# A change to a kernel

A Trainium2 kernel in Tile for eight cores. Each change is traced through the code before it is run; then its result is given, and at the end why.

## The inputs

From the reference program:

~~~python
kernel_name = 'mk_xattn_ffn_d1_seqx_r2_e051df'
~~~

The reference program's inputs, by name, type and shape, before any split over the cores:

~~~text
x: bfloat16 [8, 512, 512]
ctx_1024: bfloat16 [8, 512, 512]
L0_xattn_Wq: bfloat16 [512, 512]
L0_xattn_bq: bfloat16 [512]
L0_xattn_Wk: bfloat16 [512, 512]
L0_xattn_bk: bfloat16 [512]
L0_xattn_Wv: bfloat16 [512, 512]
L0_xattn_bv: bfloat16 [512]
L0_xattn_Wo: bfloat16 [512, 512]
L0_xattn_bo: bfloat16 [512]
L0_ffn_U1: bfloat16 [512, 128]
L0_ffn_V1: bfloat16 [128, 2048]
L0_ffn_b1: bfloat16 [2048]
L0_ffn_U2: bfloat16 [2048, 128]
L0_ffn_V2: bfloat16 [128, 512]
L0_ffn_b2: bfloat16 [512]
~~~

## The kernel

This version passes the check below.

~~~python
import math
import concourse.bass as bass
import concourse.tile as tile
from concourse import mybir
from concourse.libnrt import PhysicalAddress, logical_to_physical_core_id
from concourse.masks import make_identity
from concourse.replica_groups import get_dma_mask_from_physical
BF = mybir.dt.bfloat16
F32 = mybir.dt.float32
ALU = mybir.AluOpType
ACTF = mybir.ActivationFunctionType
POOL = mybir.EngineType.Pool
SP = mybir.EngineType.SP
ENGINES = {
    mybir.EngineType.PE, mybir.EngineType.Activation, mybir.EngineType.DVE, mybir.EngineType.Pool, mybir.EngineType.SP,
}
EPS = 1e-5
MOST = 1e30
def input_shard_spec():
    return {
        "x": (("core_a", "core_b", "hbm"), None, None),
        "ctx_1024": (("core_a", "core_b", "hbm"), None, None),
    }
def _phys(arm, rank):
    return logical_to_physical_core_id(arm.logical - arm.logical % 8 + rank, arm.node_id_4)
def kernel(tc, ins, outs):
    nc = tc.nc
    x, ctx = ins["x"], ins["ctx_1024"]
    Wq, bq = ins["L0_xattn_Wq"], ins["L0_xattn_bq"]
    Wk, bk = ins["L0_xattn_Wk"], ins["L0_xattn_bk"]
    Wv, bv = ins["L0_xattn_Wv"], ins["L0_xattn_bv"]
    Wo, bo = ins["L0_xattn_Wo"], ins["L0_xattn_bo"]
    U1, V1, b1 = ins["L0_ffn_U1"], ins["L0_ffn_V1"], ins["L0_ffn_b1"]
    U2, V2, b2 = ins["L0_ffn_U2"], ins["L0_ffn_V2"], ins["L0_ffn_b2"]
    out = outs[0]
    scale = 1.0 / math.sqrt(32.0)
    with (
        tc.sbuf_pool(name="const", bufs=1) as cp,
        tc.sbuf_pool(name="work", bufs=3) as wp,
        tc.psum_pool(name="ps", bufs=3) as psm,
    ):
        ctxT = cp.tile([128, 4, 512], BF, name="ctxT")
        wkT = cp.tile([128, 4, 512], BF, name="wkT")
        wqT = cp.tile([128, 4, 512], BF, name="wqT")
        wvT = cp.tile([128, 4, 512], BF, name="wvT")
        woT = cp.tile([128, 4, 512], BF, name="woT")
        xs = cp.tile([128, 4, 512], BF, name="xs")
        brow = cp.tile([8, 128], BF, name="brow")
        b1row = cp.tile([16, 128], BF, name="b1row")
        b1p = cp.tile([128, 128], BF, name="b1p")
        ind = cp.tile([128, 4, 4, 128], BF, name="ind")
        bvb = cp.tile([128, 512], BF, name="bvb")
        bob = cp.tile([128, 512], BF, name="bob")
        b2b = cp.tile([128, 512], BF, name="b2b")
        u1 = cp.tile([128, 4, 128], BF, name="u1")
        v1 = cp.tile([128, 2048], BF, name="v1")
        u2 = cp.tile([128, 16, 128], BF, name="u2")
        v2 = cp.tile([128, 512], BF, name="v2")
        ident = cp.tile([128, 128], BF, name="ident")
        mhalf = cp.tile([128, 4], F32, name="mhalf")
        zero = cp.tile([128, 512], BF, name="zero")
        junk = cp.tile([128, 8], F32, name="junk")
        vext = cp.tile([128, 4, 16, 33], BF, name="vext")
        bcol = cp.tile([128, 24], F32, name="bcol")
        xn = cp.tile([128, 4, 512], BF, name="xn")
        xnT = cp.tile([128, 4, 512], BF, name="xnT")
        mv = cp.tile([128, 4, 2], F32, name="mv")
        rstd = cp.tile([128, 4], F32, name="rstd")
        st = cp.tile([128, 4, 6], F32, name="st")
        KT = cp.tile([128, 4, 512], BF, name="KT")
        PA = cp.tile([128, 4, 3 * 512], BF, name="PA")
        PB = cp.tile([128, 4, 7 * 512], BF, name="PB")
        QT = cp.tile([128, 4, 512], BF, name="QT")
        xb = cp.tile([128, 4, 512], F32, name="xb")
        attnT = cp.tile([128, 4, 512], BF, name="attnT")
        res = cp.tile([128, 4, 512], BF, name="res")
        rl = cp.tile([128, 2, 4, 8, 1], F32, name="rl")
        x1 = cp.tile([128, 4, 512], BF, name="x1")
        u1c = cp.tile([128, 4, 128], BF, name="u1c")
        u1m = cp.tile([128, 128], BF, name="u1m")
        mean = cp.tile([128, 128], BF, name="mean")
        x1b = cp.tile([128, 4, 512], F32, name="x1b")
        xn2 = cp.tile([128, 4, 512], BF, name="xn2")
        xn2T = cp.tile([128, 4, 4, 128], BF, name="xn2T")
        mv2 = cp.tile([128, 4, 2], F32, name="mv2")
        st2 = cp.tile([128, 4, 6], F32, name="st2")
        rs2 = cp.tile([128, 4], F32, name="rs2")
        P1 = cp.tile([128, 512], BF, name="P1")
        HT = cp.tile([128, 16, 512], BF, name="HT")
        Q2 = cp.tile([128, 512], BF, name="Q2")
        okm = cp.tile([128, 64], F32, name="okm")
        okb = cp.tile([128, 1], BF, name="okb")
        ones = cp.tile([128, 1], BF, name="ones")
        flag = cp.tile([1, 16], F32, name="flag")
        flags = cp.tile([1, 8, 16], F32, name="flags")
        fsum = cp.tile([1, 1], F32, name="fsum")
        fint = cp.tile([1, 1], mybir.dt.int32, name="fint")
        recv = [cp.tile([128, 7, 512], BF, name=f"recv{i}") for i in range(4)]
        def bcast(v):
            return v.rearrange("(o d) -> o d", o=1).broadcast_to([128, 512])
        def transposed(dst, src, lo, hi, eng=nc.sync):
            eng.dma_start_transpose(out=dst[:, :, lo:hi], in_=src[lo:hi, :])
        sched = tc.manual_schedule(engines=ENGINES)
        sched.__enter__()
        nc.vector.memset(b1p[:], 0.0)
        xr = x[0].rearrange("(a p) d -> p a d", p=128)
        nc.sync.dma_start(out=xs[:, 0:2], in_=xr[:, 0:2])
        nc.vector.memset(junk[:], 0.0)
        nc.vector.memset(zero[:], 0.0)
        nc.scalar.activation(out=junk[:], in_=junk[:], func=ACTF.Exp, scale=1.0)
        transposed(ctxT, ctx[0], 0, 256)
        make_identity(nc, ident[:])
        nc.gpsimd.memset(mhalf[:], -0.5)
        nc.gpsimd.memset(mean[:], 1.0 / 512.0)
        nc.gpsimd.memset(ones[:], 1.0)
        nc.gpsimd.memset(vext[:, :, :, 32:33], 1.0)
        transposed(wkT, Wk, 0, 256)
        transposed(wqT, Wq, 0, 256)
        nc.scalar.activation(out=junk[0:8, :], in_=xs[0:8, 0, 0:8], func=ACTF.Identity, scale=1.0)
        nc.scalar.dma_start(out=brow[0:4, :], in_=bq.rearrange("(a b) -> a b", b=128))
        nc.scalar.dma_start(out=brow[4:8, :], in_=bk.rearrange("(a b) -> a b", b=128))
        nc.scalar.dma_start(out=xs[:, 2:4], in_=xr[:, 2:4])
        transposed(wkT, Wk, 256, 512)
        transposed(wqT, Wq, 256, 512)
        transposed(ctxT, ctx[0], 256, 512)
        transposed(wvT, Wv, 0, 512)
        nc.sync.dma_start(out=bvb[:], in_=bcast(bv))
        transposed(woT, Wo, 0, 512)
        nc.sync.dma_start(out=b1row[:], in_=b1.rearrange("(a b) -> a b", b=128))
        nc.sync.dma_start(out=b1p[0:16, :], in_=b1.rearrange("(a b) -> a b", b=128))
        nc.sync.dma_start(out=bob[:], in_=bcast(bo))
        nc.sync.dma_start(out=u1[:], in_=U1.rearrange("(a p) r -> p a r", p=128))
        nc.sync.dma_start(out=v1[:], in_=V1[:, :])
        nc.sync.dma_start(out=u2[:], in_=U2.rearrange("(a p) r -> p a r", p=128))
        nc.sync.dma_start(out=v2[:], in_=V2[:, :])
        nc.sync.dma_start(out=b2b[:], in_=bcast(b2))
        nc.gpsimd.memset(ind[:], 0.0)
        for _ in range(11):
            w = psm.tile([128, 512], F32, name="warm", tag="m")
            nc.tensor.matmul(w[:], lhsT=zero[:, 0:128], rhs=zero[:], start=True, stop=True)
        def bn1(a):
            nc.vector.bn_stats(out=st[:, a, :], in_=xs[:, a, :])
        def ln1(h):
            bn1(2 * h)
            bn1(2 * h + 1)
            var1(h)
            pow1(h)
        def var1(h):
            a2 = slice(2 * h, 2 * h + 2)
            for a in (2 * h, 2 * h + 1):
                nc.vector.bn_aggr(out=mv[:, a, :], in_=st[:, a, :])
            nc.vector.tensor_scalar(out=rstd[:, a2], in0=mv[:, a2, 1], scalar1=EPS, scalar2=None, op0=ALU.add)
        def pow1(h):
            a2 = slice(2 * h, 2 * h + 2)
            nc.gpsimd.tensor_tensor(out=rstd[:, a2], in0=rstd[:, a2], in1=mhalf[:, 0:2], op=ALU.pow)
        def ln1_apply(a):
            nc.vector.tensor_scalar(
                out=xn[:, a, :], in0=xs[:, a, :], scalar1=mv[:, a, 0:1], scalar2=rstd[:, a : a + 1],
                op0=ALU.subtract, op1=ALU.mult,
            )
        def x_transpose(a):
            xT_e(a, xT_m(a))
        def xT_m(a):
            pt = psm.tile([128, 4, 128], BF, name="ptx", tag="m")
            for d in range(4):
                nc.tensor.transpose(pt[:, d, :], xn[:, a, d * 128 : (d + 1) * 128], ident[:])
            return pt
        def xT_e(a, pt, copy=nc.vector.tensor_copy):
            copy(out=xnT[:, :, a * 128 : (a + 1) * 128], in_=pt[:])
        def proj(g, h, wT, src, dst, bofs, eng):
            if eng == "first":
                p = pool["ob"].tile([128, 512], F32, name="pp", tag="ob")[:, 0:256]
            else:
                p = psm.tile([128, 256], F32, name="pp", tag="m")
            cols = slice(h * 256, h * 256 + 256)
            for d in range(4):
                nc.tensor.matmul(
                    p[:], lhsT=wT[:, d, g * 128 : (g + 1) * 128], rhs=src[:, d, cols], start=(d == 0), stop=(d == 3)
                )
            if eng in ("first", "later"):
                return p
            evac(p, g, h, dst, bofs, eng)
        def evac(p, g, h, dst, bofs, eng):
            cols = slice(h * 256, h * 256 + 256)
            bias = bcol[:, bofs + g : bofs + g + 1]
            if eng == "act":
                nc.scalar.activation(out=dst[:, g, cols], in_=p[:], func=ACTF.Identity, bias=bias, scale=1.0)
            else:
                nc.vector.tensor_scalar(out=dst[:, g, cols], in0=p[:], scalar1=bias, scalar2=None, op0=ALU.add)
        def bias_cols(rows, lo, n):
            bias_e(bias_m(rows, n), lo, n)
        def bias_m(rows, n):
            pt = psm.tile([128, n], BF, name="ptb", tag="m")
            nc.tensor.transpose(pt[:], rows[:], ident[0:n, 0:n])
            return pt
        def bias_e(pt, lo, n):
            nc.vector.tensor_copy(out=bcol[:, lo : lo + n], in_=pt[:])
        def K(g, h, eng="dve"):
            return proj(g, h, wkT, ctxT, KT, 4, eng)
        def Q(g, h, eng="dve"):
            return proj(g, h, wqT, xnT, QT, 0, eng)
        def V(kb):
            VE(kb, VM(kb))
        def VM(kb):
            p = psm.tile([128, 16, 32], F32, name="pv", tag="m")
            for d in range(4):
                nc.tensor.matmul(
                    p[:], lhsT=ctxT[:, d, kb * 128 : (kb + 1) * 128], rhs=wvT[:, d, :], start=(d == 0), stop=(d == 3)
                )
            return p
        def VE(kb, p):
            nc.vector.tensor_tensor(
                out=vext[:, kb, :, 0:32], in0=p[:], in1=bvb[:].rearrange("p (h e) -> p h e", e=32), op=ALU.add
            )
        po = [None] * 4
        pool = {"m": psm}
        def O(i, ds):
            q = slice(i * 128, (i + 1) * 128)
            if ds[0] == 0:
                po[i] = pool["o3" if i == 3 else "m"].tile(
                    [128, 512], F32, name="po", tag="ob" if i == 3 else "m"
                )
            for d in ds:
                nc.tensor.matmul(po[i][:], lhsT=attnT[:, d, q], rhs=woT[:, d, :], start=(d == 0), stop=(d == 3))
        def res1(i):
            nc.vector.tensor_tensor(out=x1[:, i, :], in0=po[i][:], in1=xb[:, i, :], op=ALU.add)
        def bn2(i):
            nc.vector.bn_stats(out=st2[:, i, :], in_=x1[:, i, :])
        def rstd2(i):
            var2(i)
            pow2(i)
        def var2(i):
            nc.vector.bn_aggr(out=mv2[:, i, :], in_=st2[:, i, :])
            r = rs2[:, i : i + 1]
            nc.vector.tensor_scalar(out=r, in0=mv2[:, i, 1:2], scalar1=EPS, scalar2=None, op0=ALU.add)
        def pow2(i):
            r = rs2[:, i : i + 1]
            nc.gpsimd.tensor_tensor(out=r, in0=r, in1=mhalf[:, 0:1], op=ALU.pow)
        def center_m():
            p = psm.tile([128, 128], F32, name="pm", tag="m")
            for d in range(4):
                nc.tensor.matmul(p[:], lhsT=mean[:], rhs=u1[:, d, :], start=(d == 0), stop=(d == 3))
            return p
        def center_e(p):
            nc.vector.tensor_copy(out=u1m[:], in_=p[:])
        def center_p():
            nc.gpsimd.tensor_tensor(
                out=u1c[:], in0=u1[:], in1=u1m[:].rearrange("p (o r) -> p o r", o=1).broadcast_to([128, 4, 128]),
                op=ALU.subtract,
            )
        def ln2(i):
            bn2(i)
            rstd2(i)
        def add_b2(i, eng=nc.gpsimd):
            eng.tensor_tensor(out=x1b[:, i, :], in0=x1[:, i, :], in1=b2b[:], op=ALU.add)
        def add_bo(a):
            nc.gpsimd.tensor_tensor(out=xb[:, a, :], in0=xs[:, a, :], in1=bob[:], op=ALU.add)
        def up_t(i):
            up_te(i, up_tm(i))
        def up_tm(i):
            tp = psm.tile([128, 4, 128], BF, name="tpx", tag="m")
            for d in range(4):
                nc.tensor.transpose(tp[:, d, :], x1[:, i, d * 128 : (d + 1) * 128], ident[:])
            return tp
        def up_te(i, tp, copy=nc.vector.tensor_copy):
            copy(out=xn2T[:, i], in_=tp[:])
        def up_td(i):
            nc.sync.dma_start_transpose(out=xn2T[:, i], in_=x1[:, i, :])
        def up(i):
            pu = up_a(i)
            up_pe(i, up_pm(pu, up_s(i, pu)))
        def up_a(i):
            pu = psm.tile([128, 2, 128], F32, name="pu", tag="m")
            for d in range(4):
                nc.tensor.matmul(pu[:, 0], lhsT=xn2T[:, i, d, :], rhs=u1c[:, d, :], start=(d == 0), stop=(d == 3))
            return pu
        def up_s(i, pu):
            a = wp.tile([128, 128], BF, name="ua")
            nc.vector.tensor_scalar(out=a[:], in0=pu[:, 0], scalar1=rs2[:, i : i + 1], scalar2=None, op0=ALU.mult)
            return a
        def up_pm(pu, a):
            nc.tensor.matmul(pu[:, 1], lhsT=a[:], rhs=ident[:], start=True, stop=True)
            return pu
        def up_pe(i, pu, copy=nc.vector.tensor_copy):
            copy(out=P1[:, i * 128 : (i + 1) * 128], in_=pu[:, 1])
        def hidden(i, cs, mode="f"):
            for f4 in cs:
                gelu(i, f4, hid_m(i, f4, mode), mode)
        def hid_m(i, f4, mode):
            c = slice(i * 128, (i + 1) * 128)
            ph = pool["h"].tile([128, 4, 128], F32, name="ph", tag="h")
            if mode == "f":
                nc.tensor.matmul(ph[:], lhsT=b1p[:], rhs=ind[:, f4], start=True, stop=False)
            for f in range(4):
                ft = f4 * 4 + f
                nc.tensor.matmul(
                    ph[:, f, :], lhsT=v1[:, ft * 128 : (ft + 1) * 128], rhs=P1[:, c],
                    start=mode != "f", stop=(f == 3 or mode != "f"),
                )
            return ph
        def hid_d(i, f4, ph):
            hs = wp.tile([128, 4, 128], F32, name="hs")
            b = bcol[:, 8 + 4 * f4 : 12 + 4 * f4].rearrange("p (f o) -> p f o", o=1).broadcast_to([128, 4, 128])
            nc.vector.tensor_tensor(out=hs[:], in0=ph[:], in1=b, op=ALU.add)
            return hs
        def gelu(i, f4, h, mode):
            c = slice(i * 128, (i + 1) * 128)
            if mode != "b":
                nc.scalar.activation(
                    out=HT[:, f4 * 4 : f4 * 4 + 4, c], in_=h[:], func=ACTF.Gelu_apprx_tanh, scale=1.0
                )
                return
            for f in range(4):
                ft = f4 * 4 + f
                nc.scalar.activation(
                    out=HT[:, ft, c], in_=h[:, f, :], func=ACTF.Gelu_apprx_tanh,
                    bias=bcol[:, 8 + ft : 9 + ft], scale=1.0,
                )
        def down(i):
            pq = None
            for f4 in range(4):
                pq = down_m(i, f4, pq)
            down_e(i, pq)
        def down_m(i, f4, pq):
            c = slice(i * 128, (i + 1) * 128)
            if f4 == 0:
                pq = psm.tile([128, 128], F32, name="pq", tag="m")
            for ft in range(4 * f4, 4 * f4 + 4):
                nc.tensor.matmul(pq[:], lhsT=u2[:, ft, :], rhs=HT[:, ft, c], start=(ft == 0), stop=(ft == 15))
            return pq
        def down_e(i, pq, copy=nc.vector.tensor_copy):
            copy(out=Q2[:, i * 128 : (i + 1) * 128], in_=pq[:])
        def fin(i):
            fin_add(i, fin_mm(i))
        def fin_mm(i):
            py = psm.tile([128, 512], F32, name="py", tag="m")
            nc.tensor.matmul(py[:], lhsT=Q2[:, i * 128 : (i + 1) * 128], rhs=v2[:], start=True, stop=True)
            return py
        def fin_add(i, py):
            nc.vector.tensor_tensor(out=res[:, i, :], in0=py[:], in1=x1b[:, i, :], op=ALU.add)
        def health_a():
            r = rl[:].rearrange("p a g c e -> p (a g c e)")
            nc.vector.tensor_scalar(out=okm[:], in0=r, scalar1=1.0 / MOST, scalar2=None, op0=ALU.is_ge)
            nc.vector.scalar_tensor_tensor(
                out=okm[:], in0=r, scalar=MOST, in1=okm[:], op0=ALU.is_le, op1=ALU.mult
            )
            with nc.allow_low_precision("counts up to 64 are exact in bf16"):
                nc.vector.reduce_sum(out=okb[:], in_=okm[:], axis=mybir.AxisListType.X)
        def health_m():
            p = psm.tile([1, 1], F32, name="pk", tag="m")
            nc.tensor.matmul(p[:], lhsT=okb[:], rhs=ones[:], start=True, stop=True)
            return p
        def health_e(p):
            nc.vector.tensor_scalar(
                out=flag[:], in0=p[:].broadcast_to([1, 16]), scalar1=-1.0, scalar2=8192.0, op0=ALU.mult, op1=ALU.add
            )
        rounds = {
            0: [[(0, 0), (0, 1), (1, 1)], [(1, 0), (2, 0)], [(2, 1), (3, 1), (3, 0)]],
            1: [
                [(0, 2), (0, 0)], [(0, 3), (1, 3), (0, 1)], [(1, 2), (1, 0)], [(2, 2), (1, 1)],
                [(2, 3), (3, 3), (2, 0)], [(3, 2), (2, 1)], [(3, 0), (3, 1)],
            ],
        }
        place = {}
        for h, rs in rounds.items():
            for n, segs in enumerate(rs):
                o = n * 512
                for g, kb in segs:
                    q0 = max(kb * 128, h * 256)
                    place[h, g, kb] = (o, q0)
                    o += (h + 1) * 256 - q0
                assert o == (n + 1) * 512
        groups = [list(range(8))]
        def gather(cc, sems, pieces=range(4)):
            for arm in tc.SwitchCoreId([POOL, SP], n=256):
                me = arm.logical % 8
                root = PhysicalAddress.from_phys(_phys(arm, 0), arm.node_id_4)
                if me == 0:
                    inc = sum(
                        bin(get_dma_mask_from_physical(_phys(arm, r), arm.pa.phys)).count("1") for r in range(1, 8)
                    )
                    def own(i):
                        rows = slice(i * 128, (i + 1) * 128)
                        nc.sync.dma_start(out=out[0, rows, :], in_=res[:, i, :])
                    def theirs(i):
                        rows = slice(i * 128, (i + 1) * 128)
                        if len(sems) == 4:
                            cc.wait_inc(sems[i], inc, acquire=[recv[i][:]])
                        nc.sync.dma_start(out=out[1:8, rows, :].rearrange("r p d -> p r d"), in_=recv[i][:])
                    if pieces[0] == 0:
                        cc.wait_entry_barrier(synchronizes=[r[:] for r in recv])
                        own(0)
                    if len(sems) == 1:
                        cc.wait_inc(sems[0], 4 * inc, acquire=[r[:] for r in recv])
                    for i in pieces:
                        if i > 0:
                            own(i)
                            theirs(i - 1)
                    if pieces[-1] == 3:
                        theirs(3)
                else:
                    for i in pieces:
                        cc.remote_dma(
                            recv[i][:, me - 1, :], res[:, i, :], remote_sem=sems[i % len(sems)],
                            pid=root.pnc, routing_id=root.rid,
                            dma_engine_mask=get_dma_mask_from_physical(arm.pa.phys, root.phys),
                        )
        with (
            tc.psum_pool(name="po", bufs=1) as pso,
        ):
            pool["ob"] = pool["o3"] = pso
            sc = {}
            A, B = (0, 1), (2, 3)
            def SM(h, n, js):
                hi = 256 * (h + 1)
                for half in (A, B):
                    if half[0] in js:
                        t = pool["s"].tile([128, 2, 512], F32, name=f"s{half[0]}", tag=f"s{half[0]}")
                        sc.update({half[0]: t[:, 0], half[1]: t[:, 1], half: t[:]})
                for g, kb in rounds[h][n]:
                    o, q0 = place[h, g, kb]
                    o -= n * 512
                    for j in js:
                        nc.tensor.matmul(
                            sc[j][:, o : o + hi - q0],
                            lhsT=KT[32 * j : 32 * j + 32, g, kb * 128 : (kb + 1) * 128],
                            rhs=QT[32 * j : 32 * j + 32, g, q0:hi],
                            start=True, stop=True,
                        )
            def EX(h, n, js):
                P = PB if h else PA
                nc.scalar.activation(
                    out=P[:, js[0] : js[0] + 2, n * 512 : n * 512 + 512], in_=sc[js], func=ACTF.Exp, scale=scale
                )
            def diags(h, n):
                return [place[h, g, kb][0] for g, kb in rounds[h][n] if place[h, g, kb][1] == kb * 128]
            def sel(h, diag):
                P = PB if h else PA
                while diag:
                    lo = diag.pop(0)
                    w = 1
                    while diag and diag[0] == lo + w * 128:
                        diag.pop(0)
                        w += 1
                    d = P[:, :, lo : lo + w * 128].rearrange("p j (w q) -> p j w q", q=128)
                    nc.gpsimd.affine_select(
                        out=d, in_=d, pattern=[[0, 4], [0, w], [1, 128]], base=0, channel_multiplier=-1,
                        compare_op=ALU.is_ge, fill=0.0,
                    )
            def AV(g, h):
                return AVe(g, h, AVm(g, h))
            def AVm(g, h, js=(0, 1, 2, 3), ob=None):
                if ob is None:
                    ob = pso.tile([128, 512], F32, name="ob", tag="ob")
                P = PB if h else PA
                for b in range(2):
                    q = h * 256 + b * 128
                    at = []
                    for kb in range(2 * h + b + 1):
                        o, q0 = place[h, g, kb]
                        at.append((kb, o + q - q0))
                    for j in js:
                        c = (b * 4 + j) * 33
                        for n, (kb, o) in enumerate(at):
                            nc.tensor.matmul(
                                ob[:, c : c + 33], lhsT=P[:, j, o : o + 128], rhs=vext[:, kb, 4 * g + j, :],
                                start=(n == 0), stop=(n == len(at) - 1),
                            )
                return ob
            def AVe(g, h, ob):
                a = wp.tile([128, 8, 32], BF, name="at")
                o3 = ob[:, 0:264].rearrange("p (h e) -> p h e", e=33)
                r = rl[:, h, g]
                nc.vector.reciprocal(out=r, in_=o3[:, :, 32:33])
                nc.vector.tensor_tensor(out=a[:], in0=o3[:, :, 0:32], in1=r.broadcast_to([128, 8, 32]), op=ALU.mult)
                return a
            def Td(g, h, a):
                nc.sync.dma_start_transpose(
                    out=attnT[:, g, h * 256 : h * 256 + 256].rearrange("p (b q) -> p b q", b=2),
                    in_=a[:].rearrange("p h e -> p (h e)"),
                )
            def Tm(g, h, a):
                if g == 3:
                    tp = pool["o3"].tile([128, 2, 128], BF, name="tpa", tag="ob")
                else:
                    tp = psm.tile([128, 2, 128], BF, name="tpa", tag="m")
                af = a[:].rearrange("p (b h) e -> p b (h e)", b=2)
                for b in range(2):
                    nc.tensor.transpose(tp[:, b, :], af[:, b, :], ident[:])
                return tp
            def Te(g, h, tp, copy):
                copy(
                    out=attnT[:, g, h * 256 : h * 256 + 256].rearrange("p (b q) -> p b q", b=2), in_=tp[:]
                )
            with tc.psum_pool(name="pscore", bufs=1) as pss:
                pool["s"] = pss
                ln1(0)
                nc.gpsimd.affine_select(
                    out=ind[:], in_=ind[:], pattern=[[-4, 4], [-1, 4], [0, 128]], base=0, channel_multiplier=1,
                    compare_op=ALU.not_equal, fill=1.0,
                )
                ln1_apply(0)
                ln1_apply(1)
                k00 = K(0, 0, "first")
                l0 = xT_m(0)
                l1 = xT_m(1)
                xT_e(0, l0, nc.vector.tensor_copy)
                bqt = bias_m(brow, 8)
                bias_e(bqt, 0, 8)
                xT_e(1, l1, nc.scalar.copy)
                k10 = K(1, 0, "later")
                evac(k00, 0, 0, KT, 4, "dve")
                q10 = Q(1, 0, "later")
                q00 = Q(0, 0, "later")
                evac(k10, 1, 0, KT, 4, "dve")
                evac(q10, 1, 0, QT, 0, "act")
                evac(q00, 0, 0, QT, 0, "act")
                bn1(2)
                k20 = K(2, 0, "later")
                SM(0, 0, A + B)
                bn1(3)
                var1(1)
                evac(k20, 2, 0, KT, 4, "act")
                pow1(1)
                EX(0, 0, A)
                q20 = Q(2, 0, "later")
                evac(q20, 2, 0, QT, 0, "dve")
                q30 = Q(3, 0, "later")
                k11 = K(1, 1, "later")
                ln1_apply(3)
                EX(0, 0, B)
                evac(q30, 3, 0, QT, 0, "act")
                k01 = K(0, 1, "later")
                evac(k11, 1, 1, KT, 4, "act")
                evac(k01, 0, 1, KT, 4, "dve")
                SM(0, 1, A + B)
                ln1_apply(2)
                k30 = K(3, 0, "later")
                v0m = VM(0)
                l2 = xT_m(2)
                evac(k30, 3, 0, KT, 4, "dve")
                sel(0, diags(0, 0))
                l3 = xT_m(3)
                EX(0, 1, A)
                EX(0, 1, B)
                VE(0, v0m)
                SM(0, 2, A + B)
                sel(0, diags(0, 1))
                xT_e(3, l3, nc.vector.tensor_copy)
                xT_e(2, l2, nc.vector.tensor_copy)
                v1m = VM(1)
                VE(1, v1m)
                q01 = Q(0, 1, "later")
                EX(0, 2, A)
                q11 = Q(1, 1, "later")
                o00 = AVm(0, 0, A)
                EX(0, 2, B)
                AVm(0, 0, B, o00)
                evac(q01, 0, 1, QT, 0, "dve")
                SM(1, 0, A + B)
                evac(q11, 1, 1, QT, 0, "act")
                EX(1, 0, A)
                a00 = AVe(0, 0, o00)
                q31 = Q(3, 1, "later")
                o10 = AVm(1, 0, A)
                AVm(1, 0, B, o10)
                a10 = AVe(1, 0, o10)
                v3m = VM(3)
                sel(0, diags(0, 2))
                o20 = AVm(2, 0, A)
                EX(1, 0, B)
                SM(1, 1, A + B)
                add_bo(1)
                evac(q31, 3, 1, QT, 0, "dve")
                EX(1, 1, A)
                AVm(2, 0, B, o20)
                Td(1, 0, a10)
                sel(1, diags(1, 0))
                v2m = VM(2)
                q21 = Q(2, 1, "later")
                a20 = AVe(2, 0, o20)
                EX(1, 1, B)
                VE(3, v3m)
                o30 = AVm(3, 0, A)
                Td(0, 0, a00)
                VE(2, v2m)
                add_bo(0)
                AVm(3, 0, B, o30)
                SM(1, 2, A + B)
                a30 = AVe(3, 0, o30)
                k21 = K(2, 1, "later")
                evac(q21, 2, 1, QT, 0, "act")
                sel(1, diags(1, 1))
                add_bo(2)
                k31 = K(3, 1, "later")
                add_bo(3)
                EX(1, 2, B)
                o01 = AVm(0, 1, A)
                mt = center_m()
                EX(1, 2, A)
                Td(2, 0, a20)
                evac(k21, 2, 1, KT, 4, "dve")
                AVm(0, 1, B, o01)
                SM(1, 3, A + B)
                sel(1, diags(1, 2))
                evac(k31, 3, 1, KT, 4, "act")
                O(0, [0])
                Td(3, 0, a30)
                O(0, [1])
                O(0, [2])
                a01 = AVe(0, 1, o01)
                EX(1, 3, A)
                O(0, [3])
                EX(1, 3, B)
                O(1, [0])
                SM(1, 4, A)
                O(1, [1])
                SM(1, 4, B)
                center_e(mt)
                O(1, [2])
                O(1, [3])
                EX(1, 4, A)
                Td(0, 1, a01)
                res1(0)
                up_td(0)
                SM(1, 5, A)
                o11 = AVm(1, 1, A)
                center_p()
                bn2(0)
                AVm(1, 1, B, o11)
                var2(0)
                EX(1, 4, B)
                res1(1)
                sel(1, diags(1, 3))
                sel(1, diags(1, 4))
                up_td(1)
                SM(1, 5, B)
                pow2(0)
                EX(1, 5, A)
                pu0 = up_a(0)
                bn2(1)
                a11 = AVe(1, 1, o11)
                SM(1, 6, A)
                var2(1)
                w0 = up_s(0, pu0)
                o21 = AVm(2, 1, A)
                EX(1, 5, B)
                EX(1, 6, A)
                add_b2(0, nc.vector)
                SM(1, 6, B)
                Td(1, 1, a11)
                up_pm(pu0, w0)
                AVm(2, 1, B, o21)
                up_pe(0, pu0, nc.vector.tensor_copy)
                a21 = AVe(2, 1, o21)
                bt = bias_m(b1row, 16)
                bias_e(bt, 8, 16)
                pu1 = up_a(1)
                EX(1, 6, B)
            with tc.psum_pool(name="ph", bufs=4, reuse_waits="tile") as phh:
                pool["h"] = phh
                h00 = hid_m(0, 0, "d")
                sel(1, diags(1, 5))
                pow2(1)
                O(2, [0])
                o31 = AVm(3, 1, A)
                w1 = up_s(1, pu1)
                AVm(3, 1, B, o31)
                h00 = hid_d(0, 0, h00)
                h01 = hid_m(0, 1, "b")
                up_pm(pu1, w1)
                gelu(0, 0, h00, "d")
                a31 = AVe(3, 1, o31)
                t21 = Tm(2, 1, a21)
                up_pe(1, pu1, nc.vector.tensor_copy)
                h03 = hid_m(0, 3, "b")
                Te(2, 1, t21, nc.vector.tensor_copy)
                h02 = hid_m(0, 2, "d")
                with tc.collective(
                    replica_groups=groups, shared_outs=[flags[:]] + [r[:] for r in recv], sems=5
                ) as cc:
                    t31 = Tm(3, 1, a31)
                    Te(3, 1, t31, nc.vector.tensor_copy)
                    gelu(0, 1, h01, "b")
                    O(2, [1])
                    gelu(0, 3, h03, "b")
                    h02 = hid_d(0, 2, h02)
                    O(2, [2])
                    O(2, [3])
                    add_b2(1)
                    h11 = hid_m(1, 1, "b")
                    O(3, [0])
                    res1(2)
                    h12 = hid_m(1, 2, "b")
                    O(3, [1])
                    xt2 = up_tm(2)
                    bn2(2)
                    O(3, [2])
                    O(3, [3])
                    up_te(2, xt2, nc.vector.tensor_copy)
                    d0 = down_m(0, 0, None)
                    var2(2)
                    gelu(0, 2, h02, "d")
                    pu2 = up_a(2)
                    res1(3)
                    d0 = down_m(0, 1, d0)
                    d0 = down_m(0, 2, d0)
                    add_b2(2)
                    pow2(2)
                    d0 = down_m(0, 3, d0)
                    gelu(1, 2, h12, "b")
                    w2 = up_s(2, pu2)
                    h10 = hid_m(1, 0, "b")
                    bn2(3)
                    up_pm(pu2, w2)
                    gelu(1, 1, h11, "b")
                    up_pe(2, pu2, nc.vector.tensor_copy)
                    down_e(0, d0, nc.scalar.copy)
                    var2(3)
                    h13 = hid_m(1, 3, "b")
                    xt3 = up_tm(3)
                    y0 = fin_mm(0)
                    h20 = hid_m(2, 0, "d")
                    up_te(3, xt3, nc.vector.tensor_copy)
                    h21 = hid_m(2, 1, "b")
                    gelu(1, 0, h10, "b")
                    pu3 = up_a(3)
                    fin_add(0, y0)
                    pow2(3)
                    d1 = down_m(1, 0, None)
                    w3 = up_s(3, pu3)
                    d1 = down_m(1, 1, d1)
                    gelu(1, 3, h13, "b")
                    d1 = down_m(1, 2, d1)
                    d1 = down_m(1, 3, d1)
                    h20 = hid_d(2, 0, h20)
                    h22 = hid_m(2, 2, "f")
                    up_pm(pu3, w3)
                    down_e(1, d1, nc.vector.tensor_copy)
                    y1 = fin_mm(1)
                    gelu(2, 1, h21, "b")
                    gather(cc, cc.sems[0:4], [0])
                    up_pe(3, pu3, nc.vector.tensor_copy)
                    h23 = hid_m(2, 3, "b")
                    gelu(2, 0, h20, "d")
                    h31 = hid_m(3, 1, "d")
                    d2 = down_m(2, 0, None)
                    fin_add(1, y1)
                    d2 = down_m(2, 1, d2)
                    h30 = hid_m(3, 0, "d")
                    h31 = hid_d(3, 1, h31)
                    gelu(2, 2, h22, "f")
                    gelu(2, 3, h23, "b")
                    d2 = down_m(2, 2, d2)
                    gelu(3, 1, h31, "d")
                    h30 = hid_d(3, 0, h30)
                    d2 = down_m(2, 3, d2)
                    health_a()
                    h32 = hid_m(3, 2, "f")
                    down_e(2, d2, nc.scalar.copy)
                    add_b2(3)
                    y2 = fin_mm(2)
                    gather(cc, cc.sems[0:4], [1])
                    gelu(3, 0, h30, "d")
                    h33 = hid_m(3, 3, "f")
                    d3 = down_m(3, 0, None)
                    d3 = down_m(3, 1, d3)
                    fin_add(2, y2)
                    gelu(3, 2, h32, "f")
                    gelu(3, 3, h33, "f")
                    d3 = down_m(3, 2, d3)
                    d3 = down_m(3, 3, d3)
                    down_e(3, d3, nc.vector.tensor_copy)
                    pk = health_m()
                    y3 = fin_mm(3)
                    fin_add(3, y3)
                    health_e(pk)
                    gather(cc, cc.sems[0:4], [2, 3])
                    cc.remote_dma_broadcast_einops(flags[:], flag[:], remote_sem=cc.sems[4], repeat="R p f -> S p R f")
                    cc.wait_inc(cc.sems[4], 16, acquire=[flags[:]])
        nc.vector.reduce_sum(out=fsum[:], in_=flags[:, :, 0], axis=mybir.AxisListType.X)
        nc.vector.tensor_scalar(out=fint[:], in0=fsum[:], scalar1=0.5, scalar2=None, op0=ALU.is_ge)
        bad = nc.values_load(fint[0:1, 0:1], min_val=0, max_val=1)
        with tc.If(bad != 0, preferred_fallthrough_block=False):
            with (
                tc.psum_pool(name="fs", bufs=1) as fs,
                tc.psum_pool(name="fo", bufs=1) as fo,
            ):
                for b in range(4):
                    nk = (b + 1) * 128
                    qs = slice(b * 128, nk)
                    row = wp.tile([128, 16, 32], BF, name="row")
                    for g in range(4):
                        sc = fs.tile([128, 4, 512], F32, name="sc", tag="s")
                        for j in range(4):
                            nc.tensor.matmul(
                                sc[:, j, 0:nk], lhsT=QT[32 * j : 32 * j + 32, g, qs],
                                rhs=KT[32 * j : 32 * j + 32, g, 0:nk], start=True, stop=True,
                            )
                        sm = x1b
                        nc.vector.tensor_copy(out=sm[:, :, 0:nk], in_=sc[:, :, 0:nk])
                        nc.gpsimd.affine_select(
                            out=sm[:, :, qs], in_=sm[:, :, qs], pattern=[[0, 4], [-1, 128]], base=0,
                            channel_multiplier=1, compare_op=ALU.is_ge, fill=-3e38,
                        )
                        mx = wp.tile([128, 4], F32, name="mx")
                        nc.vector.reduce_max(out=mx[:], in_=sm[:, :, 0:nk], axis=mybir.AxisListType.X)
                        nc.vector.tensor_tensor(
                            out=sm[:, :, 0:nk], in0=sm[:, :, 0:nk],
                            in1=mx[:].rearrange("p (h o) -> p h o", o=1).broadcast_to([128, 4, nk]),
                            op=ALU.subtract,
                        )
                        pr = xn2
                        nc.scalar.activation(out=pr[:, :, 0:nk], in_=sm[:, :, 0:nk], func=ACTF.Exp, scale=scale)
                        ob = fo.tile([128, 4, 33], F32, name="fob", tag="o")
                        for j in range(4):
                            tp = psm.tile([128, 4, 128], BF, name="ftp", tag="m")
                            for kb in range(b + 1):
                                nc.tensor.transpose(tp[:, kb, :], pr[:, j, kb * 128 : (kb + 1) * 128], ident[:])
                            pT = wp.tile([128, 4, 128], BF, name="pT")
                            nc.vector.tensor_copy(out=pT[:, 0 : b + 1], in_=tp[:, 0 : b + 1])
                            for kb in range(b + 1):
                                nc.tensor.matmul(
                                    ob[:, j, :], lhsT=pT[:, kb, :], rhs=vext[:, kb, 4 * g + j, :],
                                    start=(kb == 0), stop=(kb == b),
                                )
                        r = wp.tile([128, 4, 1], F32, name="fr")
                        nc.vector.reciprocal(out=r[:], in_=ob[:, :, 32:33])
                        nc.vector.tensor_tensor(
                            out=row[:, 4 * g : 4 * g + 4, :], in0=ob[:, :, 0:32], in1=r[:].broadcast_to([128, 4, 32]),
                            op=ALU.mult,
                        )
                    tp = psm.tile([128, 4, 128], BF, name="ftr", tag="m")
                    rf = row[:].rearrange("p (g h) e -> p g (h e)", g=4)
                    for g in range(4):
                        nc.tensor.transpose(tp[:, g, :], rf[:, g, :], ident[:])
                    nc.vector.tensor_copy(out=attnT[:, :, qs], in_=tp[:])
            with (
                tc.psum_pool(name="fh", bufs=4) as fh,
                tc.psum_pool(name="fq", bufs=1) as fq,
            ):
                pool["h"], pool["o3"] = fh, fq
                for i in range(4):
                    O(i, range(4))
                    res1(i)
                    ln2(i)
                    add_b2(i)
                    up_t(i)
                    up(i)
                    hidden(i, range(4))
                    down(i)
                    fin(i)
            with tc.collective(replica_groups=groups, shared_outs=[r[:] for r in recv], sems=1) as cc:
                gather(cc, cc.sems)
        sched.__exit__(None, None, None)
~~~

## The check

Each version is built for the chip and then run in the instruction-level simulator with its race detector on. The run must end, and the outputs must be finite and agree with the reference within bounds. A version can fail by a data race, a semaphore race, a deadlock, NaN or inf, wrong values, a read of memory that it has not written, or a refusal by the build. The simulator fills memory that was never written with NaN and refuses most reads of bytes that still belong to an earlier tile. Tile gives a tile its slot at its first write; tiles of one tag take their slots in the order in which the code first writes them, while other ready work may be reordered; a deadlock over slots is found when the kernel is built.

## Change 1, to the kernel above

~~~diff
--- before.py
+++ after.py
@@ -95,7 +95,7 @@
         flags = cp.tile([1, 8, 16], F32, name="flags")
         fsum = cp.tile([1, 1], F32, name="fsum")
         fint = cp.tile([1, 1], mybir.dt.int32, name="fint")
-        recv = [cp.tile([128, 7, 512], BF, name=f"recv{i}") for i in range(4)]
+        recv = [cp.tile([128, 7, 512 if i < 3 else 256], BF, name=f"recv{i}") for i in range(5)]
         def bcast(v):
             return v.rearrange("(o d) -> o d", o=1).broadcast_to([128, 512])
         def transposed(dst, src, lo, hi, eng=nc.sync):
@@ -131,9 +131,10 @@
         nc.sync.dma_start(out=bob[:], in_=bcast(bo))
         nc.sync.dma_start(out=u1[:], in_=U1.rearrange("(a p) r -> p a r", p=128))
         nc.sync.dma_start(out=v1[:], in_=V1[:, :])
-        nc.sync.dma_start(out=u2[:], in_=U2.rearrange("(a p) r -> p a r", p=128))
-        nc.sync.dma_start(out=v2[:], in_=V2[:, :])
-        nc.sync.dma_start(out=b2b[:], in_=bcast(b2))
+        def last_loads():
+            nc.sync.dma_start(out=u2[:], in_=U2.rearrange("(a p) r -> p a r", p=128))
+            nc.sync.dma_start(out=v2[:], in_=V2[:, :])
+            nc.sync.dma_start(out=b2b[:], in_=bcast(b2))
         nc.gpsimd.memset(ind[:], 0.0)
         for _ in range(11):
             w = psm.tile([128, 512], F32, name="warm", tag="m")
@@ -332,12 +333,12 @@
             copy(out=Q2[:, i * 128 : (i + 1) * 128], in_=pq[:])
         def fin(i):
             fin_add(i, fin_mm(i))
-        def fin_mm(i):
+        def fin_mm(i, c=slice(0, 512)):
             py = psm.tile([128, 512], F32, name="py", tag="m")
-            nc.tensor.matmul(py[:], lhsT=Q2[:, i * 128 : (i + 1) * 128], rhs=v2[:], start=True, stop=True)
+            nc.tensor.matmul(py[:, c], lhsT=Q2[:, i * 128 : (i + 1) * 128], rhs=v2[:, c], start=True, stop=True)
             return py
-        def fin_add(i, py):
-            nc.vector.tensor_tensor(out=res[:, i, :], in0=py[:], in1=x1b[:, i, :], op=ALU.add)
+        def fin_add(i, py, c=slice(0, 512)):
+            nc.vector.tensor_tensor(out=res[:, i, c], in0=py[:, c], in1=x1b[:, i, c], op=ALU.add)
         def health_a():
             r = rl[:].rearrange("p a g c e -> p (a g c e)")
             nc.vector.tensor_scalar(out=okm[:], in0=r, scalar1=1.0 / MOST, scalar2=None, op0=ALU.is_ge)
@@ -371,7 +372,10 @@
                     o += (h + 1) * 256 - q0
                 assert o == (n + 1) * 512
         groups = [list(range(8))]
-        def gather(cc, sems, pieces=range(4)):
+        def piece(i):
+            b, c = min(i, 3), slice(0, 512) if i < 3 else slice((i - 3) * 256, (i - 2) * 256)
+            return b, slice(b * 128, (b + 1) * 128), c
+        def gather(cc, sems, pieces=range(5)):
             for arm in tc.SwitchCoreId([POOL, SP], n=256):
                 me = arm.logical % 8
                 root = PhysicalAddress.from_phys(_phys(arm, 0), arm.node_id_4)
@@ -380,28 +384,29 @@
                         bin(get_dma_mask_from_physical(_phys(arm, r), arm.pa.phys)).count("1") for r in range(1, 8)
                     )
                     def own(i):
-                        rows = slice(i * 128, (i + 1) * 128)
-                        nc.sync.dma_start(out=out[0, rows, :], in_=res[:, i, :])
+                        b, rows, c = piece(i)
+                        nc.sync.dma_start(out=out[0, rows, c], in_=res[:, b, c])
                     def theirs(i):
-                        rows = slice(i * 128, (i + 1) * 128)
-                        if len(sems) == 4:
+                        b, rows, c = piece(i)
+                        if len(sems) == 5:
                             cc.wait_inc(sems[i], inc, acquire=[recv[i][:]])
-                        nc.sync.dma_start(out=out[1:8, rows, :].rearrange("r p d -> p r d"), in_=recv[i][:])
+                        nc.sync.dma_start(out=out[1:8, rows, c].rearrange("r p d -> p r d"), in_=recv[i][:])
                     if pieces[0] == 0:
                         cc.wait_entry_barrier(synchronizes=[r[:] for r in recv])
                         own(0)
                     if len(sems) == 1:
-                        cc.wait_inc(sems[0], 4 * inc, acquire=[r[:] for r in recv])
+                        cc.wait_inc(sems[0], 5 * inc, acquire=[r[:] for r in recv])
                     for i in pieces:
                         if i > 0:
                             own(i)
                             theirs(i - 1)
-                    if pieces[-1] == 3:
-                        theirs(3)
+                    if pieces[-1] == 4:
+                        theirs(4)
                 else:
                     for i in pieces:
+                        b, rows, c = piece(i)
                         cc.remote_dma(
-                            recv[i][:, me - 1, :], res[:, i, :], remote_sem=sems[i % len(sems)],
+                            recv[i][:, me - 1, :], res[:, b, c], remote_sem=sems[i % len(sems)],
                             pid=root.pnc, routing_id=root.rid,
                             dma_engine_mask=get_dma_mask_from_physical(arm.pa.phys, root.phys),
                         )
@@ -677,7 +682,7 @@
                 Te(2, 1, t21, nc.vector.tensor_copy)
                 h02 = hid_m(0, 2, "d")
                 with tc.collective(
-                    replica_groups=groups, shared_outs=[flags[:]] + [r[:] for r in recv], sems=5
+                    replica_groups=groups, shared_outs=[flags[:]] + [r[:] for r in recv], sems=6
                 ) as cc:
                     t31 = Tm(3, 1, a31)
                     Te(3, 1, t31, nc.vector.tensor_copy)
@@ -739,7 +744,7 @@
                     down_e(1, d1, nc.vector.tensor_copy)
                     y1 = fin_mm(1)
                     gelu(2, 1, h21, "b")
-                    gather(cc, cc.sems[0:4], [0])
+                    gather(cc, cc.sems[0:5], [0])
                     up_pe(3, pu3, nc.vector.tensor_copy)
                     h23 = hid_m(2, 3, "b")
                     gelu(2, 0, h20, "d")
@@ -760,7 +765,7 @@
                     down_e(2, d2, nc.scalar.copy)
                     add_b2(3)
                     y2 = fin_mm(2)
-                    gather(cc, cc.sems[0:4], [1])
+                    gather(cc, cc.sems[0:5], [1])
                     gelu(3, 0, h30, "d")
                     h33 = hid_m(3, 3, "f")
                     d3 = down_m(3, 0, None)
@@ -772,12 +777,15 @@
                     d3 = down_m(3, 3, d3)
                     down_e(3, d3, nc.vector.tensor_copy)
                     pk = health_m()
-                    y3 = fin_mm(3)
-                    fin_add(3, y3)
                     health_e(pk)
-                    gather(cc, cc.sems[0:4], [2, 3])
-                    cc.remote_dma_broadcast_einops(flags[:], flag[:], remote_sem=cc.sems[4], repeat="R p f -> S p R f")
-                    cc.wait_inc(cc.sems[4], 16, acquire=[flags[:]])
+                    last_loads()
+                    y3a = fin_mm(3, slice(0, 256))
+                    fin_add(3, y3a, slice(0, 256))
+                    y3b = fin_mm(3, slice(256, 512))
+                    fin_add(3, y3b, slice(256, 512))
+                    gather(cc, cc.sems[0:5], [2, 3, 4])
+                    cc.remote_dma_broadcast_einops(flags[:], flag[:], remote_sem=cc.sems[5], repeat="R p f -> S p R f")
+                    cc.wait_inc(cc.sems[5], 16, acquire=[flags[:]])
         nc.vector.reduce_sum(out=fsum[:], in_=flags[:, :, 0], axis=mybir.AxisListType.X)
         nc.vector.tensor_scalar(out=fint[:], in0=fsum[:], scalar1=0.5, scalar2=None, op0=ALU.is_ge)
         bad = nc.values_load(fint[0:1, 0:1], min_val=0, max_val=1)
~~~

### Trace

1. The diff in order.
- `recv`: four tiles `[128, 7, 512]` become five, the last two `[128, 7, 256]`.
- The loads of `u2`, `v2` and `b2b` move into `def last_loads()`, so they are not issued at that place.
- `fin_mm` and `fin_add` take a column slice `c`, touching `py` (tag "m"), `v2`, `res` and `x1b`.
- `piece(i)` maps a piece to a row block, its rows and its columns. `gather` defaults to `range(5)`.
- `own`, `theirs` and the `remote_dma` source use `piece`. The semaphore test is against 5, the single-semaphore wait is `5 * inc`, and the last piece is 4.
- `sems=5` becomes 6, and the three calls pass `cc.sems[0:5]`.
- The tail: `health_e(pk)` moves ahead of the last block, `last_loads()` is called, block 3 is finished in two halves, the gather takes `[2, 3, 4]`, and the flag semaphore becomes index 5.

2. `recv` bytes per partition. Before: 4 x 7 x 512 x 2 = 28672. After: 3 x 7168 + 2 x 3584 = 28672. SBUF use is unchanged.

3. `piece` by hand. i = 0 gives b = 0, rows 0 to 127, columns 0 to 511. i = 2 gives rows 256 to 383, all columns. i = 3 gives b = 3, rows 384 to 511, columns 0 to 255. i = 4 gives b = min(4, 3) = 3 and columns 256 to 511. The source `res[:, b, c]` for i = 4 is `[128, 256]`, and `recv[4][:, me - 1, :]` is `[128, 256]`. The store `out[1:8, rows, c].rearrange("r p d -> p r d")` is `[128, 7, 256]`, which matches `recv[4][:]`. The shapes agree and the five pieces cover the output once.

4. Does every piece get stored and waited for on core 0? Call `[0]`: entry barrier, `own(0)`; the loop skips 0. Call `[1]`: `own(1)`, `theirs(0)`. Call `[2, 3, 4]`: `own(2)`, `theirs(1)`, `own(3)`, `theirs(2)`, `own(4)`, `theirs(3)`, and `pieces[-1] == 4` gives `theirs(4)`. Each semaphore 0 to 4 receives one transfer from each of the seven senders and is waited for once at `inc`. Index 5 is used only by the flags, and `sems=6` provides it. In the fallback, `sems[i % 1]` gets five pieces from each sender and the wait is `5 * inc`. The counts balance, with no semaphore shared between pieces in the main path.

5. Column halves in PSUM. `py[:, c]` writes 256 fp32 columns with `start=True, stop=True` into a tile of one bank, and `fin_add` reads exactly those columns. y3a and y3b are separate tiles of tag "m", so the unwritten half of each is never read. The matmul's flag clears bits in its own bank only, and no other group is open in it. This holds.

6. `health_e(pk)` ahead of `fin_add`: `pk` is written by `health_m` just before and `flag` is read by the broadcast later. Freeing `pk` earlier only helps tag "m". No problem.

7. Now the moved loads: who writes `u2`, `v2` and `b2b` before their first reads? In the old code the sync queue was handed the three loads in the opening section. A search for other writers of these names: `u2` is otherwise only read in `down_m`, `v2` only in `fin_mm`, `b2b` only in `add_b2`. No memset touches them. The only writer left is `last_loads()`.

8. Where is it called? After `pk = health_m()` and `health_e(pk)`, inside the collective, near the end. The `def` itself issues nothing. Readers that the code places ahead of it:
- `add_b2(0, nc.vector)`, in the score section before `SM(1, 6, B)`, reads `b2b[:]` as `in1`.
- `add_b2(1)`, `add_b2(2)` and `add_b2(3)` read it too.
- `d0 = down_m(0, 0, None)` reads `u2[:, 0, :]` as `lhsT`; by `down_m(3, 3, d3)` all 16 blocks have been read for all four row blocks.
- `y0 = fin_mm(0)`, then y1 and y2, read `v2`.
Only y3a and y3b read `v2` after the call.

9. Could the scheduler lift the loads ahead of those reads? The Tile dependency tracker works from access history in traced order, so a write traced after a read becomes write-after-read: the load must wait for the readers. `tc.manual_schedule(engines=ENGINES)` also covers SP. Nothing turns the later write into the producer of the earlier read. At `add_b2(0, nc.vector)` the tile `b2b` has had no write at all; a tile gets its slot at its first write, so at that point it has not even been given one.

10. Do those bytes perhaps hold valid data anyway? `b2b` is a fresh tile of a pool with `bufs=1` and its own name. The simulator fills memory never written with NaN. The sum `x1b[:, 0, :] = x1 + b2b` would take NaN, and `u2` would feed NaN into `Q2` through `down_m`. Whether it is caught at the read itself or seen as a NaN downstream, the cause is the unwritten read, and it is on the main path of every core.

11. Could the fallback block hide it? `tc.If(bad != 0)` runs after the loads and would recompute, but the reads of step 8 come earlier and are unconditional. `rl` does not depend on the three tiles, so the flag does not raise `bad` either.

12. Weighing. The piece split, semaphore counts and space close cleanly. The deferred loads leave `b2b`, `u2` and `v2` read before any write, certain on every schedule, with `add_b2(0, nc.vector)` the first reader in code order. The forecast is a refused read of unwritten memory; a NaN showing up in `x1b` is the second choice.

Verdict before the run: it reads memory that it has not written, or goes out of bounds (chance of passing: 2 in 100).

### Result

The version read memory that it had not written, or went out of bounds.

~~~text
concourse.bass_interp.WorkerFailure: Worker process crashed during simulation: 1 (exit code 1), 2 (exit code 1), 3 (exit code 1), 4 (exit code 1), 5 (exit code 1), 6 (exit code 1), 7 (exit code 1), 8 (exit code 1)
Worker 1 raised RuntimeError: Attempt to read data for sbuf tensor b2b_115 (id: 18) accessed memory that's uninitialized
(The other workers' errors are in this exception's `raised`, and on stderr.)
~~~

## Trying a fix

Step 8 found this fault: `b2b_115`, read uninitialized, is the tile `b2b` that `add_b2(0, nc.vector)` reads before the late `last_loads()`. `u2` and `v2` have the same slip. One call straight after the `def` supplies all three; the late call must go.

~~~diff
--- before.py
+++ after.py
@@ -136,4 +136,5 @@
             nc.sync.dma_start(out=v2[:], in_=V2[:, :])
             nc.sync.dma_start(out=b2b[:], in_=bcast(b2))
+        last_loads()
         nc.gpsimd.memset(ind[:], 0.0)
         for _ in range(11):
@@ -779,5 +780,4 @@
                     pk = health_m()
                     health_e(pk)
-                    last_loads()
                     y3a = fin_mm(3, slice(0, 256))
                     fin_add(3, y3a, slice(0, 256))
~~~

The three loads are issued in their old order on the sync queue, ahead of `add_b2`, `down_m` and `fin_mm`, so every read has its producer. What stays new is the split tail: five pieces, six semaphores, two more "m" tiles, each evacuated in code order. The counts balance at `inc` per piece and `5 * inc` in the fallback. A second fault hidden in that tail is the remaining, small risk. Chance of passing: 90 in 100.

The patched version passed the check.

The run confirms that the patched version passes the check; it was not run on a chip. The patch cures the fault, and no order is added beyond that of the first kernel. It gives up the deferral of the three loads, which are issued where they were before; the split tail stays. The forecast's "two more "m" tiles" is wrong: y3a and y3b replace y3, so there is one more.

## Why change 1 failed

A load must be traced before the first read that needs the data it brings: a load traced after a read of the same bytes can only be ordered behind it. The rule comes from the code and the message. Before the change, the three `dma_start` lines in the opening section stood ahead of every reader.

A chip would be harmed too: by the code, the four `add_b2` adds, the down products and the first three final products would use whatever bytes lay in SBUF, giving wrong outputs (not run).

The trace in hindsight. The forecast was right. Steps 7 and 8 decided it. Step 10 left open whether a refused read or a NaN downstream would show; the result settles it as a refused read. Step 9 is loose on one point: it adds the missing slot from the first-write rule, while the message reports uninitialized bytes of a named tensor, so the slot remark was not what stopped the run. The counts of steps 2 to 4 recompute, and the patched version passed with them unchanged. One sentence of step 8 is false: it says that only y3a and y3b read `v2` after the call, but `fin(i)` in the fallback block also calls `fin_mm` there. The forecast did not rest on it.

To carry over. When a change moves loads into a helper function, find its call and check that it stands before the first read of every tile it fills, here `b2b`, `u2` and `v2`.
